# A change to a kernel

A Trainium2 kernel in raw Bass. Each change is traced through the code before it is run; then its result is given, and at the end why.

## The inputs

From the reference program:

~~~python
kernel_name = 'mk_conv_preact_d4_conv_nhwc192_1e7ddb'
~~~

The reference program's inputs, by name, type and shape:

~~~text
x: float32 [4, 64, 64, 192]
L0_conv_in_proj_weight: float32 [768, 192]
L0_conv_out_proj_weight: float32 [192, 384]
L0_conv_x_proj_weight: float32 [4, 44, 384]
L0_conv_dt_projs_weight: float32 [4, 384, 12]
L0_conv_dt_projs_bias: float32 [4, 384]
L0_conv_A_logs: float32 [1536, 16]
L0_conv_Ds: float32 [1536]
L0_conv_out_norm_weight: float32 [384]
L0_conv_out_norm_bias: float32 [384]
L1_conv_in_proj_w: float32 [768, 192]
L1_conv_conv_w: float32 [384, 1, 3, 3]
L1_conv_conv_b: float32 [384]
L1_conv_x_proj_w: float32 [4, 44, 384]
L1_conv_dt_w: float32 [4, 384, 12]
L1_conv_dt_bias: float32 [4, 384]
L1_conv_A_logs: float32 [1536, 16]
L1_conv_Ds: float32 [1536]
L1_conv_ln_w: float32 [384]
L1_conv_ln_b: float32 [384]
L1_conv_out_proj_w: float32 [192, 384]
L2_conv_in_proj_w: float32 [768, 192]
L2_conv_conv_w: float32 [384, 1, 3, 3]
L2_conv_conv_b: float32 [384]
L2_conv_x_proj_weight: float32 [4, 128, 384]
L2_conv_dt_projs_weight: float32 [4, 384, 96]
L2_conv_dt_projs_bias: float32 [4, 384]
L2_conv_A_logs: float32 [1536, 16]
L2_conv_Ds: float32 [1536]
L2_conv_ln_gamma: float32 [384]
L2_conv_ln_beta: float32 [384]
L2_conv_out_proj_w: float32 [192, 384]
L3_conv_in_proj_w: float32 [768, 192]
L3_conv_conv_w: float32 [3, 3, 1, 384]
L3_conv_conv_b: float32 [384]
L3_conv_x_proj_weight: float32 [4, 44, 384]
L3_conv_dt_projs_weight: float32 [4, 384, 12]
L3_conv_dt_projs_bias: float32 [4, 384]
L3_conv_A_logs: float32 [1536, 16]
L3_conv_Ds: float32 [1536]
L3_conv_ln_gamma: float32 [384]
L3_conv_ln_beta: float32 [384]
L3_conv_out_proj_w: float32 [192, 384]
~~~

## The kernel

This version passes the check below. Parts that the changes do not touch are left out, as marked.

~~~python
import numpy as np
import concourse.bass as bass
from concourse import mybir
from contextlib import ExitStack
F32 = mybir.dt.float32
ALU = mybir.AluOpType
ACT = mybir.ActivationFunctionType
AX = mybir.AxisListType
P = 128
IMAGES, H, W = 4, 64, 64
L = H * W
DM, DI, NS, K = 192, 384, 16, 4
GROUPS = 32
CB = 96
NCB = DM // CB
NDB = DI // P
# ... lines 17 to 27 stand in the diff
GN_EPS = 1e-5
LN_EPS = (1e-6, 1e-6, 1e-5, 1e-5)
# ... lines 30 to 52 stand in the diff
        a_neg = sb("a_neg", [P, K, NDB, NS])
        dsum = sb("dsum", [P, NDB])
        gn_mean = sb("gn_mean", [CB, NCB])
        gn_chan = sb("gn_chan", [CB, NCB, 2])
        gn_dev = sb("gn_dev", [CB, NCB])
        gn_sum = sb("gn_sum", [CB, NCB])
        gn_rstd = sb("gn_rstd", [CB, NCB])
        gn_bias = sb("gn_bias", [CB, NCB])
# ... lines 61 to 85 stand in the diff
        out_w = regB[:, o:o + NDB * DM].rearrange("p (d c) -> p d c", d=NDB); o += NDB * DM
        tap_w = regB[:, o:o + PE_TAPS * NDB * P].rearrange("p (k d j) -> p k d j", k=PE_TAPS, d=NDB)
        xn = spare[0:CB, 0:2 * NCB * T].rearrange("p (q c t) -> p q c t", q=2, c=NCB)
# ... lines 89 to 95 left out
        ps = ctx.enter_context(nc.psum_tensor("ps", [P, 8, T], F32))
        xd_dram = [nc.dram_tensor(f"xd_{l}", (K, NCH, RANK[l] + 2 * NS, T), F32).ap() for l in range(3)]
        x_dram = nc.dram_tensor("x_keep", (CB, NCB, L), F32).ap()
        sems = [ctx.enter_context(nc.semaphore(f"s{i}")) for i in range(32)]
        all_sems = range(sems[0].num, sems[-1].num + 1)
        assert [s.num for s in sems] == list(all_sems)
# ... lines 102 to 107 left out
        def in_order(view, k, d, n):
            at = n if k < 2 else n * -1 + (NCH - 1)
            v = view[:, d, :]
            if k % 2 == 0:
                return v[:, bass.ds(at * T, T)]
            return v.rearrange("p (h w) -> p w h", w=W)[:, bass.ds(at * RW, RW), :]
        def as_chunk(tile, k):
            return tile if k % 2 == 0 else tile.rearrange("p (w h) -> p w h", h=H)
        with nc.Block(no_gpsimd_drain=True) as block:
            loaded, = sems[:1]
# ... lines 118 to 130 stand in the diff
             bias_made, tap_made, border, xn_made, in_mm, pad_made, cv_mm, cv_step,
             cv_used, act_own, dve_own, a_made) = sems[:24]
            weights = 32 if last else 64
# ... lines 134 to 137 left out
            with nc.Block(no_gpsimd_drain=True) as block:
                @block.sync
                def _(sp):
                    if l == 0:
                        for h, loaded in enumerate((x_half0, x_half1)):
                            at = slice(h * L // 2, (h + 1) * L // 2)
                            sp.dma_start(xT[:, :, at], image_of(x_in, b)[:, :, at]).then_inc(loaded, 16)
                    sp.dma_start(in_w, w_in[l]).then_inc(in_loaded, 16)
                    sp.dma_start(vec[:], vecs[l]).then_inc(w_ready, 16)
                    sp.dma_start(out_w, w_out[l]).then_inc(w_ready, 16)
# ... lines 148 to 154 stand in the diff
                    if l == 0:
                        sp.wait_ge(x_half0, 16)
                        sp.wait_ge(x_half1, 16)
                    sp.wait_ge(in_loaded, 16)
                    sp.wait_ge(w_ready, weights)
                @block.gpsimd
                def _(pool):
# ... lines 162 to 168 left out
                def _(dve):
# ... lines 170 to 172 left out
                    if l == 0:
                        for h, loaded in enumerate((x_half0, x_half1)):
                            dve.wait_ge(loaded, 16)
                            with dve.Fori(0, NCH // 2) as j:
                                chunk_stats(j + h * (NCH // 2), stats_made)
                        dve.wait_ge(stats_made, NCH * NCB)
# ... lines 179 to 183 left out
                    nc.vector.tensor_scalar(gn_mean[:], ps[0:CB, 6, 0:NCB], -1.0, None,
                                            ALU.mult).then_inc(mean_made, 1)
# ... lines 186 to 290 left out
                def _(pe):
# ... lines 292 to 300 left out
                    with pe.Fori(0, NCH // 2) as j:
                        for q in range(2):
                            c = j * 2 + q
                            pe.wait_ge(xn_made, c * NCB + NCB)
# ... lines 305 to 327 left out
                                        start=tap == 0, stop=tap == PE_TAPS - 1)
                                last_mm.then_inc(cv_mm, 1)
            nc.all_engine_barrier(sems_to_clear=all_sems)
# ... lines 331 to 384 stand in the diff
                            sp.wait_ge(xd_mm, k * NCH + NCH)
# ... lines 386 to 404 stand in the diff
                    def project_x(k, n, bank):
                        if k > 1:
                            pe.wait_ge(xw_loaded, (k - 1) * 16)
                        for d in range(NDB):
                            mm = nc.tensor.matmul(as_chunk(ps[0:M, bank, :], k),
                                                  xp_w[:, k % 2, d, 0:M], in_order(u, k, d, n),
# ... lines 411 to 507 stand in the diff
                    for d in range(NDB):
                        nc.scalar.activation(skip_w[:, d, :], ident[:], ACT.Copy,
                                             scale=dsum[:, d:d + 1])
                    with act.Fori(0, NCH // 2) as j:
                        for q in range(2):
                            n = j * 2 + q
                            act.wait_ge(xd_mm, n + 1)
# ... lines 515 to 632 stand in the diff
            last = l == 3
            (in_loaded, x_half0, x_half1, out_loaded, ys_half, ys_made, ss_half, ss_made,
             stats_made, x_out, xn_made, in_mm, z_made, y_made, mean_mm, yc_made, sq_made, var_mm,
             ln_made, rs_made, yn_made, aff_made, gate_made, out_mm, res_made) = sems[:25]
            XN_FREE, Z_FREE, YC_FREE, RES_FREE = 2, 2, 2, 2
            PAIRS = NCH // 2
            with nc.Block(no_gpsimd_drain=True) as block:
                @block.sync
                def _(sp):
                    if not last:
                        kept = image_of(x_in, b) if l == 0 else x_dram
                        sp.dma_start(in_w, w_in[l]).then_inc(in_loaded, 16)
                        for h, loaded in enumerate((x_half0, x_half1)):
                            at = slice(h * L // 2, (h + 1) * L // 2)
                            sp.dma_start(xT[:, :, at], kept[:, :, at]).then_inc(loaded, 16)
                        sp.dma_start(out_w, w_out[l]).then_inc(out_loaded, 16)
                        for loaded in (in_loaded, x_half0, x_half1, out_loaded):
                            sp.wait_ge(loaded, 16)
# ... lines 651 to 655 left out
                def _(pe):
# ... lines 657 to 659 left out
                    with pe.Fori(0, NCH // 2) as j:
                        for q in range(2):
                            c = j * 2 + q
                            pe.wait_ge(xn_made, c * NCB + NCB)
                            pe.wait_ge(z_made, c + 1)
                            for d in range(NDB):
                                for cb in range(NCB):
                                    mm = nc.tensor.matmul(
# ... lines 668 to 840 left out
                def _(pool):
# ... lines 842 to 855 left out
                    def gate(p):
                        for c in (2 * p, 2 * p + 1):
                            pool.wait_ge(aff_made, c * NDB + NDB)
                            nc.gpsimd.tensor_tensor(yc[:, c % 4], yc[:, c % 4],
                                                    u[:, :, bass.ds(c * T, T)],
                                                    ALU.mult).then_inc(gate_made, 1)
# ... lines 862 to 875 left out
def _blocks(a, blocks, axis):
    s = a.shape
    a = a.reshape(s[:axis] + (blocks, s[axis] // blocks) + s[axis + 1:])
    return np.ascontiguousarray(np.moveaxis(a, axis + 1, 0))
def kernel(**inputs):
# ... lines 881 to 883 left out
    names = (
        dict(i="in_proj_weight", o="out_proj_weight", x="x_proj_weight", t="dt_projs_weight",
             tb="dt_projs_bias", w="out_norm_weight", b="out_norm_bias"),
        dict(i="in_proj_w", o="out_proj_w", x="x_proj_w", t="dt_w", tb="dt_bias", w="ln_w", b="ln_b"),
        dict(i="in_proj_w", o="out_proj_w", x="x_proj_weight", t="dt_projs_weight",
             tb="dt_projs_bias", w="ln_gamma", b="ln_beta"),
        dict(i="in_proj_w", o="out_proj_w", x="x_proj_weight", t="dt_projs_weight",
             tb="dt_projs_bias", w="ln_gamma", b="ln_beta"),
    )
    arrays = {
# ... lines 894 to 899 stand in the diff
    }
    zeros = np.zeros
    for l, n in enumerate(names):
        def of(key):
            return a[f"L{l}_conv_{key}"]
        arrays[f"w_in{l}"] = _blocks(of(n["i"]).T, NCB, 0)
        arrays[f"w_out{l}"] = _blocks(of(n["o"]).T, NDB, 0)
# ... lines 907 to 913 stand in the diff
        if l == 0:
            taps, cb = zeros((P, NDB, TAPS), np.float32), zeros((P, NDB), np.float32)
# ... lines 916 to 922 stand in the diff
    nc = bacc.Bacc("TRN2", target_bir_lowering=False, num_devices=1,
                   dynamic_dma_scratch_size=1024)
# ... lines 925 to 931 stand in the diff
    r = run_bass_kernel_spmd(nc, [{name + "_in": v for name, v in arrays.items()}], core_ids=[0])
    got = np.asarray(r.results[0]["x_out"])
    return np.ascontiguousarray(got.transpose(0, 3, 2, 1)).reshape(IMAGES, H, W, DM)
~~~

## The check

Each version is built for the chip and then run in the instruction-level simulator with its race detector on. The run must end, and the outputs must be finite and agree with the reference within bounds. A version can fail by a data race, a semaphore race, a deadlock, NaN or inf, wrong values, a read of memory that it has not written, or a refusal by the build. The simulator fills memory that was never written with NaN and refuses most reads of bytes that still belong to an earlier tile.

## Change 1, to the kernel above

~~~diff
--- before.py
+++ after.py
@@ -17,11 +17,15 @@
 T = 512
 NCH = L // T
 RW = T // W
-SG = 4
-NG = NS // SG
-ITEMS = NG * NDB
+PAIRS = NS // 2
 RING = 4
-TP = T + 2
+ROWS, RT = 2, 64
+QS = T // (ROWS * RT)
+PE_LAG, PE_Y = 3, 4
+PE_Z, PE_XD, PE_BT, PE_TR = 0, 2, 1, 5
+ACT_IN, ACT_LOG, ACT_XD, ACT_Y, ACT_TR = 0, 1, 3, 4, 6
+DVE_DT, DVE_DIAG = 1, (2, 3)
+POOL_DTU = 1
 PW = W + 2
 TAPS = 9
 PE_TAPS = 4
@@ -30,23 +34,26 @@
 RANK = (12, 12, 96)
 MAX_LOG = 83.0
 LN_SLACK = 2.0 ** -23
-V_DTB = 0
-V_D = V_DTB + K * NDB
+V_D = 0
 V_ALOG = V_D + K * NDB
 V_LNW = V_ALOG + K * NDB * NS
 V_LNB = V_LNW + NDB
 V_CB = V_LNB + NDB
 V_TAP = V_CB + NDB
 V_ALL = V_TAP + NDB * TAPS
+B_SCAN = (2 * RING + 4 + 2 + 1 + 2 + 1 + 1 + 3 + 1) * T
+B_OUT = NCB * 2 * DI + NDB * DM + 2 * NDB * T + 2 * T + NCB * NCH * 6
+B_ALL = max(B_SCAN, B_OUT)
 def wait(eng, sem, value):
     if not (isinstance(value, int) and value <= 0):
         eng.wait_ge(sem, value)
-def build(nc, x_in, ident_in, group_in, ones_in, w_in, w_out, w_xp, w_dt, vecs, out):
+def build(nc, x_in, ident_in, fold_in, group_in, ones_in, w_in, w_out, w_xp, w_dt, vecs, out):
     ctx = ExitStack()
     with ctx:
         def sb(name, shape):
             return ctx.enter_context(nc.sbuf_tensor(name, shape, F32))
         ident = sb("ident", [P, P])
+        fold = sb("fold", [P, RT])
         group_mean = sb("group_mean", [CB, CB])
         chan_mean = sb("chan_mean", [P, P])
         vec = sb("vec", [P, V_ALL])
@@ -61,25 +68,30 @@
         ln_eps = sb("ln_eps", [P, 1])
         gn_eps = sb("gn_eps", [CB, 1])
         xp_w = sb("xp_w", [P, 2, NDB, P])
-        dt_w = sb("dt_w", [CB, 2, DI])
+        dt_w = sb("dt_w", [P, 2, DI])
         u = sb("u", [P, NDB, L])
         pad = sb("pad", [P, NDB, PW * PW])
         y_acc = pad[:, :, 0:L]
         skip_w = pad[:, :, L:L + P]
-        regA = sb("regA", [P, 2 * 2 * SG * T + RING * SG * TP])
-        regB = sb("regB", [P, 2 * 2 * NDB * T + T + 2 * 2 * T + 2 * SG * TP])
+        regA = sb("regA", [P, 2 * QS * PAIRS * 2 * RT + NS * T])
+        regB = sb("regB", [P, B_ALL])
         xT = regA[0:CB, 0:NCB * L].rearrange("p (c t) -> p c t", c=NCB)
         spare = regA[:, NCB * L:2 * NCB * L]
-        bc = regA[:, 0:4 * SG * T].rearrange("p (q b n t) -> p q b n t", q=2, b=2, n=SG)
-        ring = regA[:, 4 * SG * T:].rearrange("p (r n t) -> p r n t", r=RING, n=SG)
-        runs = slice(1, 1 + T)
         o = 0
-        dt = regB[:, o:o + 2 * NDB * T].rearrange("p (q d t) -> p q d t", q=2, d=NDB); o += 2 * NDB * T
-        dtu = regB[:, o:o + 2 * NDB * T].rearrange("p (q d t) -> p q d t", q=2, d=NDB); o += 2 * NDB * T
+        diag = regA[:, o:o + 2 * QS * PAIRS * 2 * RT].rearrange("p (c q g t) -> p c q g t", c=2, q=QS, g=PAIRS); o += 2 * QS * PAIRS * 2 * RT
+        c_all = regA[:, o:o + NS * T].rearrange("p (g s t) -> p g s t", g=PAIRS, s=2)
+        o = 0
+        dt = regB[:, o:o + 2 * T].rearrange("p (q t) -> p q t", q=2); o += 2 * T
+        dtu = regB[:, o:o + T]; o += T
+        dtuT = regB[:, o:o + 2 * T].rearrange("p (u q d) -> p u q d", u=2, q=QS); o += 2 * T
         dts = regB[:, o:o + T]; o += T
-        sp_t = regB[:, o:o + 4 * T].rearrange("p (q s t) -> p q s t", q=2, s=2); o += 4 * T
-        decays = regB[:, o:o + 2 * SG * TP].rearrange("p (q s t) -> p q s t", q=2, s=SG)
-        xd_sb2 = regB[:, 0:2 * T].rearrange("p (q t) -> p q t", q=2)
+        brow = regB[0:NS, o:o + T]; o += T
+        sp_t = regB[:, o:o + 3 * T].rearrange("p (s t) -> p s t", s=3); o += 3 * T
+        xd_out = regB[:, o:o + T]; o += T
+        decays = regB[:, o:o + 4 * T].rearrange("p (q s t) -> p q s t", q=2, s=2); o += 4 * T
+        ring = regB[:, o:o + 2 * RING * T].rearrange("p (r s t) -> p r s t", r=RING, s=2); o += 2 * RING * T
+        assert o == B_SCAN
+        xd_sb2 = dt
         carry = sb("carry", [P, NDB, NS])
         o = 0
         in_w = regB[0:CB, o:o + NCB * 2 * DI].rearrange("p (c e) -> p c e", c=NCB); o += NCB * 2 * DI
@@ -118,13 +130,16 @@
             @block.sync
             def _(sp):
                 sp.dma_start(ident[:], ident_in).then_inc(loaded, 16)
+                sp.dma_start(fold[:], fold_in).then_inc(loaded, 16)
                 sp.dma_start(group_mean[:], group_in).then_inc(loaded, 16)
                 sp.dma_start(chan_mean[:], ones_in).then_inc(loaded, 16)
-                sp.wait_ge(loaded, 48)
+                sp.wait_ge(loaded, 64)
             @block.vector
             def _(dve):
                 nc.vector.memset(gn_eps[:], GN_EPS)
         nc.all_engine_barrier(sems_to_clear=all_sems)
+        def chunk_of(k, n, half_n):
+            return k, n, half_n, k * NCH + n
         def norm_conv(l, b):
             conv, last = l > 0, l == 3
             (x_half0, x_half1, stats_made, in_loaded, w_ready, x_saved, sum_made, sum_mm, mean_made, sq_made, var_mm, rstd_made,
@@ -148,7 +163,7 @@
                     if not last:
                         M = RANK[l] + 2 * NS
                         sp.dma_start(xp_w[:, :, :, 0:M], w_xp[l][:, 0:2]).then_inc(w_ready, 16)
-                        sp.dma_start(dt_w[0:RANK[l]], w_dt[l][:, 0:2]).then_inc(w_ready, 16)
+                        sp.dma_start(dt_w[0:RANK[l] + 1], w_dt[l][:, 0:2]).then_inc(w_ready, 16)
                     if l in (1, 2):
                         sp.dma_start(x_dram, xT).then_inc(x_saved, 16)
                         sp.wait_ge(x_saved, 16)
@@ -331,54 +346,65 @@
         def scan(l):
             R = RANK[l]
             M = R + 2 * NS
-            (bc_q0, bc_q1, dts_loaded, padded, xd_mm, xd_copied, xd_pre, xd_stored, z_mm, z_read,
-             sp_abs, sp_exp, sp_ready, sp_half, dt_made, dtu_made, b_made, a_made, scanned,
-             carried, g_made, y_mm, y_kept, xw_loaded, dw_loaded) = sems[:25]
-            bc_loaded = (bc_q0, bc_q1)
-            Y_BANK, X_BANK = 4, 7
-            PADS = 4
+            (c_q0, c_q1, c_q2, c_q3, dts_loaded, brow_loaded, ones_set, xd_mm, xd_copied, xd_pre, xd_stored,
+             z_mm, sp_abs, sp_exp, sp_ln, sp_half, dt_made, dtu_made, tr_mm, dtT_made, bt_mm, diag_made,
+             a_made, b_made, scanned, carried, g_made, y_mm, y_kept, xw_loaded, dw_loaded) = sems[:31]
+            c_loaded = (c_q0, c_q1, c_q2, c_q3)
+            Y_BANK, Z_BANK, T_BANK = 4, 6, 7
             PRE_FREE = 2
             COPIED = PRE_FREE + NCH
-            PE_Z = 0
-            ACT_SP = (3, 5, 7)
-            DVE_SP = (5, 7, 9)
-            POOL_SP = (None, 8, 10)
-            PE_XD, ACT_XD = 5, 10
-            PE_Y = 3 * NDB
-            ACT_Y = (2, 3, 4)
-            def chunk(k, n, half):
-                return k, n, half, k * NCH + n
+            LAST = chunk_of(K - 1, NCH - 1, NCH // 2 - 1)
             def chunks(eng, step):
                 for k in range(K):
-                    before = chunk(k - 1, NCH - 1, NCH // 2 - 1) if k else None
-                    after = chunk(k + 1, 0, 0) if k + 1 < K else None
-                    step(chunk(k, 0, 0), before, chunk(k, 1, 0), 0)
+                    before = chunk_of(k - 1, NCH - 1, NCH // 2 - 1) if k else None
+                    after = chunk_of(k + 1, 0, 0) if k + 1 < K else None
+                    step(chunk_of(k, 0, 0), before, chunk_of(k, 1, 0), 0)
                     with eng.Fori(0, NCH // 2 - 1) as j:
-                        c = [chunk(k, j * 2 + i, j + i // 2) for i in range(4)]
+                        c = [chunk_of(k, j * 2 + i, j + i // 2) for i in range(4)]
                         step(c[1], c[0], c[2], 1)
                         step(c[2], c[1], c[3], 0)
-                    step(chunk(k, NCH - 1, NCH // 2 - 1), chunk(k, NCH - 2, NCH // 2 - 1), after, 1)
+                    step(chunk_of(k, NCH - 1, NCH // 2 - 1), chunk_of(k, NCH - 2, NCH // 2 - 1), after, 1)
             def xd_of(k, n):
                 return xd_dram[l][k][bass.ds(n, 1)].rearrange("o m t -> (o m) t")
-            def make_dtu(eng, c, d, par):
-                k, n, _, S = c
-                eng.wait_ge(dt_made, S * NDB + d + 1)
-                eng.tensor_tensor(as_chunk(dtu[:, par, d, :], k), as_chunk(dt[:, par, d, :], k),
-                                  in_order(u, k, d, n), ALU.mult).then_inc(dtu_made, 1)
+            def behind(this, before, d, g, lag):
+                at = d * PAIRS + g - lag
+                c = this if at >= 0 else before
+                return c and (c, *divmod(at % (NDB * PAIRS), PAIRS))
+            def following(this, after, d):
+                return (this, d + 1) if d + 1 < NDB else after and (after, 0)
+            def unit(c, d):
+                return c[3] * NDB + d
+            def half(c, d, g):
+                return (c[3] * NDB + d) * PAIRS + g
+            def par_of(c, par, this, d):
+                return (par + (c is not this) + d) % 2
             with nc.Block(no_gpsimd_drain=True) as block:
                 @block.sync
                 def _(sp):
-                    def load_dts(c):
+                    def load_rows(c):
                         k, n, _, S = c
                         wait(sp, z_mm, NDB * S)
+                        wait(sp, bt_mm, S)
                         sp.dma_start(dts[0:R], xd_of(k, n)[0:R]).then_inc(dts_loaded, 16)
+                        for i in range(ROWS):
+                            src = xd_of(k, n)[R:R + NS, i * (T // ROWS):(i + 1) * (T // ROWS)]
+                            sp.dma_start(brow.rearrange("m (q i r) -> m i q r", i=ROWS, q=QS)[:, i],
+                                         src.rearrange("m (q r) -> m q r", q=QS)).then_inc(brow_loaded, 16)
+                    def load_c(c, h):
+                        k, n, _, _ = c
+                        src = xd_of(k, n)[R + NS + 4 * h:R + NS + 4 * h + 4].rearrange("(g s) t -> g s t", s=2)
+                        sp.dma_start(c_all[:, 2 * h:2 * h + 2], src.partition_broadcast(P)
+                                     ).then_inc(c_loaded[h], 16)
                     sp.sem_inc(xd_pre, 16 * PRE_FREE)
                     for n in range(NCH):
                         sp.wait_ge(xd_copied, PRE_FREE + n + 1)
                         sp.wait_ge(xd_pre, (PRE_FREE + n) * 16)
                         sp.dma_start(xd_of(0, n), xd_sb2[0:M, n % 2, :]).then_inc(xd_pre, 16)
                     sp.wait_ge(xd_pre, (PRE_FREE + NCH) * 16)
-                    load_dts(chunk(0, 0, 0))
+                    sp.wait_ge(ones_set, 1)
+                    load_rows(chunk_of(0, 0, 0))
+                    for h in range(PAIRS // 2):
+                        load_c(chunk_of(0, 0, 0), h)
                     def step(this, before, after, par):
                         k, n, _, S = this
                         if isinstance(n, int) and n == 0 and 0 < k < K - 1:
@@ -386,19 +412,15 @@
                             sp.dma_start(xp_w[:, (k + 1) % 2, :, 0:M], w_xp[l][:, k + 1]
                                          ).then_inc(xw_loaded, 16)
                             sp.wait_ge(z_mm, NDB * k * NCH)
-                            sp.dma_start(dt_w[0:R, (k + 1) % 2], w_dt[l][:, k + 1]
+                            sp.dma_start(dt_w[0:R + 1, (k + 1) % 2], w_dt[l][:, k + 1]
                                          ).then_inc(dw_loaded, 16)
                         if after:
                             if after[0]:
                                 sp.wait_ge(xd_stored, (after[3] - NCH + 1) * 16)
-                            load_dts(after)
-                        for g in range(NG):
-                            wait(sp, b_made, (S * NG + g - 1) * NDB)
-                            wait(sp, g_made, (S * NG + g - 1) * NDB)
-                            src = xd_of(k, n)[R:M].rearrange("(b g n) t -> g b n t", b=2, g=NG)[g]
-                            for b in range(2):
-                                sp.dma_start(bc[:, g % 2, b], src[b].partition_broadcast(P)
-                                             ).then_inc(bc_loaded[g % 2], 16)
+                            load_rows(after)
+                            for h in range(PAIRS // 2):
+                                sp.wait_ge(g_made, half(this, NDB - 1, 2 * h + 1) + 1)
+                                load_c(after, h)
                     chunks(sp, step)
                 @block.tensor
                 def _(pe):
@@ -411,97 +433,141 @@
                                                   start=d == 0, stop=d == NDB - 1)
                         mm.then_inc(xd_mm, 1)
                     def project_dt(c, d):
-                        k, n, half, S = c
-                        wait(pe, z_read, (S - 1) * NDB + d + 1)
+                        k, n, _, S = c
+                        wait(pe, dt_made, unit(c, d))
                         if d == 0:
                             if k > 1:
                                 pe.wait_ge(dw_loaded, (k - 1) * 16)
                             pe.wait_ge(dts_loaded, (S + 1) * 16)
-                        nc.tensor.matmul(ps[:, d, :], dt_w[0:R, k % 2, d * P:(d + 1) * P],
-                                         dts[0:R], start=True, stop=True).then_inc(z_mm, 1)
+                        nc.tensor.matmul(ps[:, Z_BANK, :], dt_w[0:R + 1, k % 2, d * P:(d + 1) * P],
+                                         dts[0:R + 1], start=True, stop=True).then_inc(z_mm, 1)
+                    def turn_b(c):
+                        S = c[3]
+                        pe.wait_ge(brow_loaded, (S + 1) * ROWS * 16)
+                        for q in range(QS):
+                            mm = nc.tensor.matmul(ps[:, T_BANK, q * NS:(q + 1) * NS],
+                                                  brow[:, q * P:(q + 1) * P], ident[0:NS, 0:NS],
+                                                  start=True, stop=True)
+                        mm.then_inc(bt_mm, 1)
+                    def turn_dtu(c, d):
+                        pe.wait_ge(dtu_made, unit(c, d) + 1)
+                        for q in range(QS):
+                            mm = nc.tensor.transpose(ps[:, T_BANK, q * P:(q + 1) * P],
+                                                     dtu[:, q * P:(q + 1) * P],
+                                                     ident[:])
+                        mm.then_inc(tr_mm, 1)
+                    def inputs(c, d, g, up, cp):
+                        J = half(c, d, g)
+                        if g == 0:
+                            pe.wait_ge(dtT_made, unit(c, d) + 1)
+                        if d == 0:
+                            pe.wait_ge(diag_made, (c[3] + 1) * QS)
+                        wait(pe, scanned, 2 * (J - 1))
+                        for q in range(QS):
+                            for i in range(ROWS):
+                                at = slice(i * RT, (i + 1) * RT)
+                                mm = nc.tensor.matmul(ps[:, 2 * (g % 2) + i, q * 2 * RT:(q + 1) * 2 * RT],
+                                                      dtuT[at, up, q, :], diag[at, cp, q, g],
+                                                      start=True, stop=True)
+                        mm.then_inc(b_made, 1)
+                    def sums(c, d, g, up):
+                        k, n, _, S = c
+                        U, J = unit(c, d), half(c, d, g)
+                        bank = Y_BANK + up
+                        if g == 0:
+                            wait(pe, y_kept, U - 1)
+                        if g == PE_Y:
+                            if k == 0:
+                                w, src = skip_w[:, d, :], u
+                            else:
+                                w, src = ident[:], y_acc
+                                pe.wait_ge(y_kept, U - NDB + 1)
+                            nc.tensor.matmul(as_chunk(ps[:, bank, :], k), w,
+                                             in_order(src, k, d, n), start=False, stop=False)
+                        pe.wait_ge(g_made, J + 1)
+                        for s in range(2):
+                            mm = nc.tensor.matmul(ps[:, bank, :], ident[:], ring[:, g % RING, s],
+                                                  start=g == 0 and s == 0,
+                                                  stop=g == PAIRS - 1 and s == 1)
+                        mm.then_inc(y_mm, 1)
                     with pe.Fori(0, NCH // 2) as j:
                         for q in range(2):
                             n = j * 2 + q
                             pe.wait_ge(xd_copied, n + 1)
                             project_x(0, n, 3 + 4 * q)
-                    for d in range(NDB):
-                        project_dt(chunk(0, 0, 0), d)
+                    first = chunk_of(0, 0, 0)
+                    pe.wait_ge(xd_copied, COPIED)
+                    turn_b(first)
+                    project_dt(first, 0)
+                    pe.wait_ge(diag_made, QS)
+                    turn_dtu(first, 0)
                     def step(this, before, after, par):
                         k, n, _, S = this
-                        for i in range(ITEMS):
-                            g, d = divmod(i, NDB)
-                            if after and i == PE_Z:
-                                for dn in range(NDB):
-                                    project_dt(after, dn)
-                            if i == PE_XD and k + 1 < K:
-                                pe.wait_ge(xd_copied, S + COPIED)
-                                project_x(k + 1, n, X_BANK)
-                            if g == 0:
-                                wait(pe, y_kept, (S - 1) * NDB + d + 1)
-                            if i - d == PE_Y:
-                                if k == 0:
-                                    w, src = skip_w[:, d, :], u
-                                else:
-                                    w, src = ident[:], y_acc
-                                    pe.wait_ge(y_kept, S * NDB)
-                                nc.tensor.matmul(as_chunk(ps[:, Y_BANK + d, :], k), w,
-                                                 in_order(src, k, d, n), start=False, stop=False)
-                            pe.wait_ge(g_made, S * ITEMS + i + 1)
-                            for s in range(SG):
-                                mm = nc.tensor.matmul(ps[:, Y_BANK + d, :], ident[:],
-                                                      ring[:, i % RING, s, runs],
-                                                      start=g == 0 and s == 0,
-                                                      stop=g == NG - 1 and s == SG - 1)
-                            mm.then_inc(y_mm, 1)
+                        for d in range(NDB):
+                            nxt = following(this, after, d)
+                            for g in range(PAIRS):
+                                inputs(this, d, g, (par + d) % 2, par)
+                                if (old := behind(this, before, d, g, PE_LAG)):
+                                    sums(*old, par_of(old[0], par, this, old[1]))
+                                if nxt and g == PE_Z:
+                                    project_dt(*nxt)
+                                if d == 0 and g == PE_XD and k + 1 < K:
+                                    pe.wait_ge(dtT_made, unit(this, 0) + 1)
+                                    project_x(k + 1, n, T_BANK)
+                                if d == 1 and g == PE_BT and after:
+                                    pe.wait_ge(dtT_made, unit(this, 1) + 1)
+                                    turn_b(after)
+                                if nxt and g == PE_TR:
+                                    if d == 0 and k + 1 < K:
+                                        pe.wait_ge(xd_copied, COPIED + S + 1)
+                                    elif d == 1 and after:
+                                        pe.wait_ge(diag_made, (S + 2) * QS)
+                                    pe.wait_ge(dtT_made, unit(this, d) + 1)
+                                    turn_dtu(*nxt)
                     chunks(pe, step)
+                    for g in range(PAIRS - PE_LAG, PAIRS):
+                        sums(LAST, NDB - 1, g, (1 + NDB - 1) % 2)
                 @block.scalar
                 def _(act):
-                    def softplus(c, d, part, par):
+                    def softplus_in(c, d):
+                        U = unit(c, d)
+                        act.wait_ge(z_mm, U + 1)
+                        wait(act, dt_made, U)
+                        nc.scalar.activation(sp_t[:, 0], ps[:, Z_BANK, :], ACT.Relu).then_inc(sp_abs, 1)
+                        nc.scalar.activation(sp_t[:, 1], ps[:, Z_BANK, :], ACT.Abs).then_inc(sp_abs, 1)
+                    def softplus_log(c, d):
+                        U = unit(c, d)
+                        act.wait_ge(sp_abs, 2 * U + 2)
+                        nc.scalar.activation(ps[:, Z_BANK, :], sp_t[:, 1], ACT.Exp,
+                                             scale=-1.0).then_inc(sp_exp, 1)
+                        act.wait_ge(sp_exp, U + 1)
+                        nc.scalar.activation(sp_t[:, 2], ps[:, Z_BANK, :], ACT.Ln,
+                                             bias=1.0).then_inc(sp_ln, 1)
+                    def keep_turned(c, d, up):
+                        U = unit(c, d)
+                        act.wait_ge(tr_mm, U + 1)
+                        wait(act, b_made, (U - 1) * PAIRS)
+                        nc.scalar.activation(dtuT[:, up].rearrange("p q d -> p (q d)"), ps[:, T_BANK, :],
+                                             ACT.Copy).then_inc(dtT_made, 1)
+                    def keep_last(c, d, g):
+                        act.wait_ge(scanned, 2 * half(c, d, g) + 2)
+                        nc.scalar.activation(carry[:, d, 2 * g:2 * g + 2],
+                                             ring[:, g % RING, :, T - 1 if c[0] < 2 else 0],
+                                             ACT.Copy).then_inc(carried, 1)
+                    def make_decays(c, d, g, up):
+                        J = half(c, d, g)
+                        if g == 0:
+                            act.wait_ge(dt_made, unit(c, d) + 1)
+                        wait(act, scanned, 2 * (J - 1))
+                        for s in range(2):
+                            nc.scalar.activation(
+                                decays[:, g % 2, s], dt[:, up, :], ACT.Exp,
+                                scale=a_neg[:, c[0], d, 2 * g + s:2 * g + s + 1]).then_inc(a_made, 1)
+                    def keep_y(c, d, up):
                         k, n, _, S = c
-                        t = sp_t[:, (par + d) % 2]
-                        bias = vec[:, V_DTB + k * NDB + d:V_DTB + k * NDB + d + 1]
-                        z = S * NDB + d
-                        if part == 0:
-                            act.wait_ge(z_mm, z + 1)
-                            wait(act, dt_made, z - 1)
-                            if d == 0:
-                                wait(act, xd_stored, ((K - 1) * NCH if k == K - 1 and not (
-                                    isinstance(n, int) and n == 0) else S - 1) * 16)
-                            nc.scalar.activation(t[:, 0, :], ps[:, d, :], ACT.Abs,
-                                                 bias=bias).then_inc(sp_abs, 1)
-                            nc.scalar.activation(dt[:, par, d, :], ps[:, d, :], ACT.Relu,
-                                                 bias=bias).then_inc(z_read, 1)
-                        elif part == 1:
-                            act.wait_ge(sp_abs, z + 1)
-                            nc.scalar.activation(t[:, 0, :], t[:, 0, :], ACT.Exp,
-                                                 scale=-1.0).then_inc(sp_exp, 1)
-                        else:
-                            act.wait_ge(sp_exp, z + 1)
-                            nc.scalar.activation(t[:, 1, :], t[:, 0, :], ACT.Ln,
-                                                 bias=1.0).then_inc(sp_ready, 1)
-                    def keep_last(c, i):
-                        g, d = divmod(i, NDB)
-                        act.wait_ge(padded, PADS + c[3] * ITEMS + i + 1)
-                        nc.scalar.activation(carry[:, d, g * SG:(g + 1) * SG],
-                                             ring[:, i % RING, :, T if c[0] < 2 else 1],
-                                             ACT.Copy).then_inc(carried, 1)
-                    def start_runs(c, i):
-                        k, n, _, S = c
-                        g, d = divmod(i, NDB)
-                        if isinstance(n, int) and n == 0:
-                            if S == 0 and i == 0:
-                                act.wait_ge(padded, PADS)
-                            last = decays[:, i % 2, :, 0]
-                        else:
-                            act.wait_ge(carried, (S - 1) * ITEMS + i + 1)
-                            last = carry[:, d, g * SG:(g + 1) * SG]
-                        nc.scalar.activation(ring[:, i % RING, :, 0 if k < 2 else TP - 1], last,
-                                             ACT.Copy).then_inc(padded, 1)
-                    def keep_y(c, d):
-                        k, n, _, S = c
-                        act.wait_ge(y_mm, S * ITEMS + ITEMS - NDB + d + 1)
+                        act.wait_ge(y_mm, half(c, d, PAIRS - 1) + 1)
                         nc.scalar.activation(in_order(y_acc, k, d, n),
-                                             as_chunk(ps[:, Y_BANK + d, :], k),
+                                             as_chunk(ps[:, Y_BANK + up, :], k),
                                              ACT.Copy).then_inc(y_kept, 1)
                     nc.scalar.preload_act_table_set("natural_log_exp_and_others")
                     act.sem_inc(xd_copied, PRE_FREE)
@@ -515,118 +581,122 @@
                             act.wait_ge(xd_pre, (n + 1) * 16)
                             nc.scalar.activation(xd_sb2[0:M, q, :], ps[0:M, 3 + 4 * q, :],
                                                  ACT.Copy).then_inc(xd_copied, 1)
-                    for d in range(NDB):
-                        for part in range(3):
-                            softplus(chunk(0, 0, 0), d, part, 0)
+                    first = chunk_of(0, 0, 0)
+                    softplus_in(first, 0)
+                    softplus_log(first, 0)
+                    keep_turned(first, 0, 0)
                     def step(this, before, after, par):
                         k, n, _, S = this
-                        for i in range(ITEMS):
-                            g, d = divmod(i, NDB)
-                            if g == 0:
-                                act.wait_ge(dt_made, S * NDB + d + 1)
-                            wait(act, scanned, S * ITEMS + i - 1)
-                            if i >= 2:
-                                keep_last(this, i - 2)
-                            elif before:
-                                keep_last(before, i - 2 + ITEMS)
-                            start_runs(this, i)
-                            for s in range(SG):
-                                nc.scalar.activation(
-                                    decays[:, i % 2, s, runs], dt[:, par, d, :], ACT.Exp,
-                                    scale=a_neg[:, k, d, g * SG + s:g * SG + s + 1]).then_inc(a_made, 1)
-                            if before and i in ACT_Y:
-                                keep_y(before, ACT_Y.index(i))
-                            if after:
-                                for dn, at in enumerate(ACT_SP):
-                                    if i - at in range(3):
-                                        softplus(after, dn, i - at, 1 - par)
-                            if k + 1 < K and i == ACT_XD:
-                                act.wait_ge(xd_mm, S + NCH + 1)
-                                act.wait_ge(dt_made, (S + 1) * NDB + 2)
-                                nc.scalar.activation(sp_t[0:M, par, 0, :], ps[0:M, X_BANK, :],
-                                                     ACT.Copy).then_inc(xd_copied, 1)
-                            if k + 1 < K and i == ACT_XD + 1:
-                                act.wait_ge(xd_copied, S + COPIED + 1)
-                                act.dma_start(xd_of(k + 1, n), sp_t[0:M, par, 0, :]).then_inc(xd_stored, 16)
+                        for d in range(NDB):
+                            nxt = following(this, after, d)
+                            np_ = nxt and par_of(nxt[0], par, this, nxt[1])
+                            for g in range(PAIRS):
+                                if (old := behind(this, before, d, g, 2)):
+                                    keep_last(*old)
+                                make_decays(this, d, g, (par + d) % 2)
+                                if nxt and g == ACT_IN:
+                                    softplus_in(*nxt)
+                                if nxt and g == ACT_LOG:
+                                    softplus_log(*nxt)
+                                if d == 0 and k + 1 < K and g == ACT_XD:
+                                    act.wait_ge(xd_mm, S + NCH + 1)
+                                    wait(act, xd_stored, S * 16)
+                                    nc.scalar.activation(xd_out[0:M], ps[0:M, T_BANK, :],
+                                                         ACT.Copy).then_inc(xd_copied, 1)
+                                if d == 0 and k + 1 < K and g == ACT_XD + 1:
+                                    act.wait_ge(xd_copied, COPIED + S + 1)
+                                    act.dma_start(xd_of(k + 1, n), xd_out[0:M]).then_inc(xd_stored, 16)
+                                if g == ACT_Y and (old := behind(this, before, d, 0, PAIRS)):
+                                    keep_y(old[0], old[1], par_of(old[0], par, this, old[1]))
+                                if nxt and g == ACT_TR:
+                                    keep_turned(*nxt, np_)
                     chunks(act, step)
-                    end = chunk(K - 1, NCH - 1, NCH // 2 - 1)
-                    for i in (ITEMS - 2, ITEMS - 1):
-                        act.wait_ge(scanned, end[3] * ITEMS + i + 1)
-                        keep_last(end, i)
-                    for d in range(NDB):
-                        keep_y(end, d)
+                    for g in (PAIRS - 2, PAIRS - 1):
+                        keep_last(LAST, NDB - 1, g)
+                    keep_y(LAST, NDB - 1, NDB % 2)
                 @block.vector
                 def _(dve):
-                    def guard(c, d, par):
-                        t = sp_t[:, (par + d) % 2]
-                        dve.wait_ge(sp_ready, c[3] * NDB + d + 1)
-                        nc.vector.scalar_tensor_tensor(t[:, 1, :], t[:, 1, :], LN_SLACK, t[:, 0, :],
+                    def make_dt(c, d, up):
+                        U = unit(c, d)
+                        dve.wait_ge(sp_ln, U + 1)
+                        nc.vector.scalar_tensor_tensor(ps[:, Z_BANK, :], sp_t[:, 2], LN_SLACK, ps[:, Z_BANK, :],
                                                        ALU.add, ALU.min).then_inc(sp_half, 1)
-                    def make_dt(c, d, par):
-                        t = sp_t[:, (par + d) % 2]
-                        dve.wait_ge(sp_half, c[3] * NDB + d + 1)
-                        nc.vector.tensor_tensor(dt[:, par, d, :], t[:, 1, :], dt[:, par, d, :],
+                        dve.wait_ge(sp_half, U + 1)
+                        wait(dve, a_made, 2 * PAIRS * (U - 1))
+                        nc.vector.tensor_tensor(dt[:, up, :], ps[:, Z_BANK, :], sp_t[:, 0],
                                                 ALU.add).then_inc(dt_made, 1)
+                    def make_diag(c, q, cp):
+                        S = c[3]
+                        dve.wait_ge(bt_mm, S + 1)
+                        wait(dve, b_made, (S - 1) * NDB * PAIRS)
+                        bt = ps[:, T_BANK, q * NS:(q + 1) * NS].rearrange("p (g o s) -> p g o s", o=1, s=2)
+                        eye = fold[:].rearrange("p (o t s) -> p o t s", o=1, s=1)
+                        nc.vector.tensor_tensor(diag[:, cp, q].rearrange("p g (t s) -> p g t s", s=2),
+                                                eye.to_broadcast([P, PAIRS, RT, 2]),
+                                                bt.to_broadcast([P, PAIRS, RT, 2]),
+                                                ALU.mult).then_inc(diag_made, 1)
+                    def scans(c, d, g):
+                        k, n, _, S = c
+                        J = half(c, d, g)
+                        b = ps[:, 2 * (g % 2):2 * (g % 2) + 2, :].rearrange("p i (t s) -> p s (i t)", s=2)
+                        dve.wait_ge(b_made, J + 1)
+                        wait(dve, y_mm, J - RING + 1)
+                        begun = isinstance(n, int) and n == 0
+                        if not begun:
+                            dve.wait_ge(carried, J - NDB * PAIRS + 1)
+                        for s in range(2):
+                            dve.wait_ge(a_made, 2 * J + s + 1)
+                            way = slice(None) if k < 2 else slice(None, None, -1)
+                            at = 2 * g + s
+                            nc.vector.tensor_tensor_scan(
+                                ring[:, g % RING, s, way], decays[:, g % 2, s, way], b[:, s, way],
+                                0.0 if begun else carry[:, d, at:at + 1], ALU.mult, ALU.add).then_inc(scanned, 1)
+                    def weigh(c, d, g):
+                        S = c[3]
                         if d == 0:
-                            make_dtu(dve, c, 0, par)
-                    def make_input(c, i, par):
-                        g, d = divmod(i, NDB)
-                        k, n, _, S = c
-                        if g == 0:
-                            dve.wait_ge(dtu_made, S * NDB + d + 1)
-                        if d == 0:
-                            dve.wait_ge(bc_loaded[g % 2], (S * 2 + g // 2 + 1) * 32)
-                        wait(dve, y_mm, S * ITEMS + i - RING + 1)
-                        nc.vector.tensor_tensor(
-                            ring[:, i % RING, :, runs], dtu[:, par, d:d + 1, :].to_broadcast([P, SG, T]),
-                            bc[:, g % 2, 0], ALU.mult).then_inc(b_made, 1)
-                    for edge in (0, TP - 1):
-                        nc.vector.memset(ring[:, :, :, edge], 0.0).then_inc(padded, 1)
-                        nc.vector.memset(decays[:, :, :, edge], 0.0).then_inc(padded, 1)
-                    for d in range(NDB):
-                        guard(chunk(0, 0, 0), d, 0)
-                        make_dt(chunk(0, 0, 0), d, 0)
-                    make_input(chunk(0, 0, 0), 0, 0)
+                            dve.wait_ge(c_loaded[g // 2], (S + 1) * 16)
+                        dve.wait_ge(carried, half(c, d, g) + 1)
+                        nc.vector.tensor_tensor(ring[:, g % RING], ring[:, g % RING], c_all[:, g],
+                                              ALU.mult).then_inc(g_made, 1)
+                    nc.vector.memset(dts[:], 1.0).then_inc(ones_set, 1)
+                    first = chunk_of(0, 0, 0)
+                    for q in range(QS):
+                        make_diag(first, q, 0)
+                    make_dt(first, 0, 0)
                     def step(this, before, after, par):
-                        k, n, _, S = this
-                        for i in range(ITEMS):
-                            g, d = divmod(i, NDB)
-                            dve.wait_ge(b_made, S * ITEMS + i + 1)
-                            dve.wait_ge(padded, PADS + S * ITEMS + i + 1)
-                            dve.wait_ge(a_made, (S * ITEMS + i + 1) * SG)
-                            h = ring[:, i % RING].rearrange("p n t -> p (n t)")
-                            decay = decays[:, i % 2].rearrange("p n t -> p (n t)")
-                            if k >= 2:
-                                h, decay = h[:, ::-1], decay[:, ::-1]
-                            nc.vector.tensor_tensor_scan(h, decay, h, 0.0, ALU.mult,
-                                                         ALU.add).then_inc(scanned, 1)
-                            if i + 1 < ITEMS:
-                                make_input(this, i + 1, par)
-                            elif after:
-                                make_input(after, 0, 1 - par)
-                            if after:
-                                for dn, at in enumerate(DVE_SP):
-                                    if i == at:
-                                        guard(after, dn, 1 - par)
-                                    if i == at + 1:
-                                        make_dt(after, dn, 1 - par)
+                        for d in range(NDB):
+                            nxt = following(this, after, d)
+                            for g in range(PAIRS):
+                                scans(this, d, g)
+                                if (old := behind(this, before, d, g, 1)):
+                                    weigh(*old)
+                                if nxt and g == DVE_DT:
+                                    make_dt(*nxt, par_of(nxt[0], par, this, nxt[1]))
+                                if d == 1 and after and g in DVE_DIAG:
+                                    for q in range(2):
+                                        make_diag(after, DVE_DIAG.index(g) * 2 + q, 1 - par)
                     chunks(dve, step)
+                    weigh(LAST, NDB - 1, PAIRS - 1)
                 @block.gpsimd
                 def _(pool):
-                    for d in range(1, NDB):
-                        make_dtu(pool, chunk(0, 0, 0), d, 0)
+                    def make_dtu(c, d, up):
+                        k, n, _, S = c
+                        U = unit(c, d)
+                        pool.wait_ge(dt_made, U + 1)
+                        wait(pool, tr_mm, U)
+                        at = in_order(u, k, d, n)
+                        at = (at.rearrange("p (i q r) -> p i q r", i=ROWS, q=QS) if k % 2 == 0 else
+                              at.rearrange("p (i q) r -> p i q r", i=ROWS))
+                        nc.gpsimd.tensor_tensor(dtu.rearrange("p (q i r) -> p i q r", i=ROWS, q=QS),
+                                                dt[:, up, :].rearrange("p (i q r) -> p i q r", i=ROWS, q=QS),
+                                                at, ALU.mult).then_inc(dtu_made, 1)
+                    make_dtu(chunk_of(0, 0, 0), 0, 0)
                     def step(this, before, after, par):
-                        S = this[3]
-                        for i in range(ITEMS):
-                            g, d = divmod(i, NDB)
-                            if d == 0:
-                                pool.wait_ge(bc_loaded[g % 2], (S * 2 + g // 2 + 1) * 32)
-                            pool.wait_ge(carried, S * ITEMS + i + 1)
-                            nc.gpsimd.tensor_tensor(ring[:, i % RING, :, runs],
-                                                    ring[:, i % RING, :, runs],
-                                                    bc[:, g % 2, 1], ALU.mult).then_inc(g_made, 1)
-                            if after and i in POOL_SP:
-                                make_dtu(pool, after, POOL_SP.index(i), 1 - par)
+                        for d in range(NDB):
+                            nxt = following(this, after, d)
+                            for g in range(PAIRS):
+                                if nxt and g == POOL_DTU:
+                                    make_dtu(*nxt, par_of(nxt[0], par, this, nxt[1]))
                     chunks(pool, step)
             nc.all_engine_barrier(sems_to_clear=all_sems)
         def out_proj(l, b):
@@ -894,6 +964,7 @@
         "x": np.ascontiguousarray(
             a["x"].reshape(-1, L, NCB, CB).transpose(0, 3, 2, 1))[:IMAGES],
         "ident": np.eye(P, dtype=np.float32),
+        "fold": np.tile(np.eye(RT, dtype=np.float32), (P // RT, 1)),
         "group_mean": np.kron(np.eye(CB * GROUPS // DM), np.full((DM // GROUPS,) * 2,
                               GROUPS / DM)).astype(np.float32),
         "chan_mean": np.full((P, P), 1.0 / DI, np.float32),
@@ -907,7 +978,8 @@
         if l < 3:
             arrays[f"w_xp{l}"] = np.ascontiguousarray(
                 _blocks(of(n["x"]), NDB, 2).transpose(0, 1, 3, 2))
-            arrays[f"w_dt{l}"] = np.ascontiguousarray(of(n["t"]).transpose(2, 0, 1))
+            arrays[f"w_dt{l}"] = np.ascontiguousarray(np.concatenate(
+                [of(n["t"]).transpose(2, 0, 1), of(n["tb"]).reshape(1, K, DI)], axis=0))
             skip = _blocks(of("Ds").reshape(K, DI), NDB, 1)
         else:
             skip = _blocks(of("Ds").reshape(DI, K).T, NDB, 1)
@@ -916,7 +988,7 @@
         else:
             cw = of("conv_w").reshape(TAPS, DI).T if l == 3 else of("conv_w").reshape(DI, TAPS)
             taps, cb = _blocks(cw, NDB, 0), _blocks(of("conv_b"), NDB, 0)
-        parts = (_blocks(of(n["tb"]), NDB, 1), skip, _blocks(of("A_logs").reshape(K, DI, NS), NDB, 1),
+        parts = (skip, _blocks(of("A_logs").reshape(K, DI, NS), NDB, 1),
                  _blocks(of(n["w"]), NDB, 0), _blocks(of(n["b"]), NDB, 0), cb, taps)
         arrays[f"vec{l}"] = np.ascontiguousarray(
             np.concatenate([p.reshape(P, -1) for p in parts], axis=1))
@@ -925,7 +997,7 @@
     ap = {name: nc.dram_tensor(name + "_in", v.shape, mybir.dt.from_np(v.dtype),
                                kind="ExternalInput").ap() for name, v in arrays.items()}
     out = nc.dram_tensor("x_out", (IMAGES, CB, NCB, L), F32, kind="ExternalOutput").ap()
-    build(nc, ap["x"], ap["ident"], ap["group_mean"], ap["chan_mean"],
+    build(nc, ap["x"], ap["ident"], ap["fold"], ap["group_mean"], ap["chan_mean"],
           [ap[f"w_in{l}"] for l in range(4)], [ap[f"w_out{l}"] for l in range(4)],
           [ap[f"w_xp{l}"] for l in range(3)], [ap[f"w_dt{l}"] for l in range(3)],
           [ap[f"vec{l}"] for l in range(4)], out)
~~~

### Trace

1. Hunks, in the diff's order.
 - Constants: PAIRS=8, ROWS=2, RT=64, QS=512/128=4, engine slots; V_DTB goes, B_ALL sizes regB.
 - `fold` [128,64] is added; dt_w grows to 128 partitions; regA holds diag and c_all; regB holds dt, dtu, dtuT, dts, brow, sp_t, xd_out, decays, ring.
 - Preamble: a fourth DMA, wait 64. `chunk_of` is hoisted.
 - norm_conv: dt_w load takes R+1 rows.
 - scan: 31 semaphores; banks 0-3 inputs, 4/5 y, 6 z, 7 shared; every engine rewritten.
 - Host: `fold`, bias row in w_dt, tb out of vec.

2. Space. diag is 2*4*8*128=8192 floats and c_all 16*512=8192, so regA is 16384, against 16416 before; `spare` ends at 2*2*4096=16384, exactly inside. B_SCAN=23*512=11776; the views are 2+1+2+1+1+3+1+4+8=23 T, so the assert holds. B_OUT=1536+576+3072+1024+96=6304. regB shrinks from 12816. Lines 89-95, which place the remaining regB views, are left out. The tuple unpacks 31 names from `sems[:31]`: c_q 4, through dw_loaded, counts to 31.

3. Token order. Does B meet dtu at the same token? brow viewed "m (q i r)" receives src i*256+q*64+r. make_dtu writes dtu as "(q i r)" from dt as "(i q r)": the same permutation. For odd k, `in_order` gives [P,8,64], and "(i q) r" makes 2x4x64, agreeing with w*64+h. The transpose of block q puts token (i,r) on partition i*64+r; turn_b puts B there too. diag[p,t,s]=fold[p,t]*B[p,2g+s], with fold two stacked eye(64). The matmul over partitions i*64..+64 yields dtu*B at column q*128+2t+s of bank 2*(g%2)+i. The scan reads "p i (t s) -> p s (i t)": i stride 512=256*2, so it merges, and time is i*256+q*64+t. Values agree.

4. Row tiles. The Trainium skill's PSUM page warns that two row tiles may not write one bank together. Here i selects both the row tile (partitions 0 or 64) and the bank, so the two never share one. Operand pairs start on the same partition. Each of these matmuls has start and stop both true, so clearing written-bits harms no open sum. The y group sits alone in bank 4 or 5, starting at g=0,s=0 and ending at g=7,s=1, with the skip matmul between as start=False.

5. Operand legality. make_diag has one PSUM input (bt) and one SBUF input. The scan has decays and carry in SBUF, b in PSUM. scalar_tensor_tensor takes one PSUM input and writes fp32 to PSUM. GpSimd touches only dtu, dt, u, all SBUF. ACT writes Exp to PSUM as fp32. All have at most three free dims.

6. First writers. dts is memset to 1.0 on all partitions, and SP waits `ones_set` before loading rows 0:R; row R stays 1 and multiplies the bias row that the host concatenates. For l=2, R+1=97 fits 128. Later k slots load `dt_w[0:R + 1, ...]`. carry is read only when not begun, after `carried >= J-24+1`, the same (d,g) one chunk earlier. ring is first written by scans. c_all is loaded by four DMAs with own semaphores. xd_sb2 aliases dt: make_dt follows sp_ln, z_mm, dts_loaded, and SP issued dts only after `xd_pre` reached 160, so the stores have read.

7. Bank 7 by hand. The prologue uses banks 3 and 7; turn_b waits COPIED=10. turn_b, then diag_made 4, then turn_dtu, then keep_turned gives dtT_made 1. Chunk 0: d=0,g=2 project_x waits dtT_made 1; ACT copies at g=3, xd_copied 11; turn_dtu(d=1) at g=5 waits 10+0+1=11. At d=1,g=1 turn_b waits dtT_made 2; DVE makes two diag blocks at g=2 and two at g=3, total 8; turn_dtu at g=5 waits (0+2)*4=8. At d=2 it waits dtT_made 3, and chunk 1's project_x waits 4. In k=3 there is no projection and only dtT_made is needed. Every write follows the last read.

8. Bank 6 and sp_t. project_dt for unit U waits dt_made U; softplus_in waits z_mm U+1 and dt_made U; Exp waits both sp_abs; Ln waits Exp; DVE waits sp_ln then sp_half. The buffers have one unit in flight, closed by dt_made.

9. Ring, decays, input banks. For J=8U+g, 8 is a multiple of both 2 and 4. Decays and inputs wait scanned 2(J-1): items through J-2 are done. scans waits y_mm J-3: item J-4 summed, which follows g_made, which follows carried. At J=5, decays wait 8 scans and the ring waits 2 sums. Closed.

10. Can the lags deadlock? DVE at J scans, then weigh(J-1) waits carried J. ACT gives that first thing in step J+1, after step J, whose decays need only scans J-2. PE at J sums J-3, weighed at DVE step J-2. keep_y at 8U+4 needs sums(8U-1), on PE at 8U+2, weighed at DVE step 8U, with its carry at ACT step 8U+1. Unit change: project at PE g=0, softplus ACT g=0,1, make_dt DVE g=1, Pool multiply, PE g=5, ACT g=6, inputs at next g=0. Each precedes its consumer. A question is turn_b at d=1,g=1: brow is issued after z_mm 3*(S+1), whose last projection is PE's d=1,g=0. It is before it, so this only stalls.

11. SP. load_c(after,h) waits weigh(this,2,2h+1); the last is DVE step d=0,g=0 of the next chunk, and c_loaded[3] is first wanted at weigh g=6. The next load_rows then waits z_mm reached at d=1,g=0. xd_stored: for S'=8 the wait is 16, the first store; ACT waits S*16 before reusing xd_out, so one store flies at once. brow's two DMAs share a semaphore, but the wait is for the whole 32(S+1), and the next pair follows bt_mm.

12. Two-slot buffers, and dtu with one slot. dt: a_made 16(U-1) covers unit U-2's decays; Pool's read of U-2 precedes b_made of U-1 through dtu_made, tr_mm, dtT_made. dtuT: b_made 8(U-1). dtu: tr_mm U. diag: b_made 24(S-1). par: 0,(1,0)x3,1, so (par+d)%2 is U's parity, and par_of adds one for a neighbour chunk.

13. y. sums g=0 waits y_kept U-1, freeing the bank of U-2. For k>0 at g=4 the wait is U-2, which keeps units through U-3; the last same-d unit of k-1, seen from n=0, is U-3. Exact. Tails: PE sums g=5,6,7; ACT keeps carries 6,7 and y with up 1; DVE weighs 7. No half is left over.

14. Removed parts. padded, its memsets, z_read and bc semaphores go with all their waits; no printed line still uses V_DTB, runs or SG. `PAIRS = NCH // 2` is local to out_proj and does not reach scan.

15. Weighing. No fault was found. The riskiest access is bank 7, written by three PE jobs and read by two engines; `pe.wait_ge(diag_made, (S + 2) * QS)` and the dtT_made and xd_copied waits close it. Remaining risk lies in the hidden regB views and builder rules for 64-row fp32 tiles. The forecast is a pass.

Verdict before the run: it passes the check (chance of passing: 83 in 100).

### Result

The version passed the check. It also gave the right result on a Trainium2 chip.

## Why change 1 passed

A near version failed with a semaphore race:

~~~text
SemaphoreRace: DVE (I-13259) waits for semaphore $100 s0 >= 48, which can be met by SP (I-436) (incremented it to 48) and also by SP (I-444) (incremented it to 64): on hardware the wait may pass after either.
~~~

From that version to this one:

~~~diff
--- before.py
+++ after.py
@@ -384,15 +384,16 @@
                     def load_rows(c):
                         k, n, _, S = c
+                        wait(sp, z_mm, NDB * S)
                         wait(sp, bt_mm, S)
+                        sp.dma_start(dts[0:R], xd_of(k, n)[0:R]).then_inc(dts_loaded, 16)
                         for i in range(ROWS):
                             src = xd_of(k, n)[R:R + NS, i * (T // ROWS):(i + 1) * (T // ROWS)]
                             sp.dma_start(brow.rearrange("m (q i r) -> m i q r", i=ROWS, q=QS)[:, i],
                                          src.rearrange("m (q r) -> m q r", q=QS)).then_inc(brow_loaded, 16)
-                        wait(sp, z_mm, NDB * S)
-                        sp.dma_start(dts[0:R], xd_of(k, n)[0:R]).then_inc(dts_loaded, 16)
-                    def load_c(c, g):
+                    def load_c(c, h):
                         k, n, _, _ = c
-                        src = xd_of(k, n)[R + NS + 2 * g:R + NS + 2 * g + 2]
-                        sp.dma_start(c_all[:, g], src.partition_broadcast(P)).then_inc(c_loaded[g % 4], 16)
+                        src = xd_of(k, n)[R + NS + 4 * h:R + NS + 4 * h + 4].rearrange("(g s) t -> g s t", s=2)
+                        sp.dma_start(c_all[:, 2 * h:2 * h + 2], src.partition_broadcast(P)
+                                     ).then_inc(c_loaded[h], 16)
                     sp.sem_inc(xd_pre, 16 * PRE_FREE)
                     for n in range(NCH):
@@ -403,7 +404,6 @@
                     sp.wait_ge(ones_set, 1)
                     load_rows(chunk_of(0, 0, 0))
-                    for g in range(PAIRS):
-                        wait(sp, c_loaded[g % 4], g // 4 * 16)
-                        load_c(chunk_of(0, 0, 0), g)
+                    for h in range(PAIRS // 2):
+                        load_c(chunk_of(0, 0, 0), h)
                     def step(this, before, after, par):
                         k, n, _, S = this
@@ -419,7 +419,7 @@
                                 sp.wait_ge(xd_stored, (after[3] - NCH + 1) * 16)
                             load_rows(after)
-                            for g in range(PAIRS):
-                                sp.wait_ge(g_made, half(this, NDB - 1, g) + 1)
-                                load_c(after, g)
+                            for h in range(PAIRS // 2):
+                                sp.wait_ge(g_made, half(this, NDB - 1, 2 * h + 1) + 1)
+                                load_c(after, h)
                     chunks(sp, step)
                 @block.tensor
@@ -655,5 +655,5 @@
                         S = c[3]
                         if d == 0:
-                            dve.wait_ge(c_loaded[g % 4], (S * 2 + g // 4 + 1) * 16)
+                            dve.wait_ge(c_loaded[g // 2], (S + 1) * 16)
                         dve.wait_ge(carried, half(c, d, g) + 1)
                         nc.vector.tensor_tensor(ring[:, g % RING], ring[:, g % RING], c_all[:, g],
~~~

The easiest place to break is the count on `c_loaded`. In the near version `c_loaded[g % 4]` served both row pair g and row pair g+4. For S=1, `weigh(after, 0, 0)` waited (1*2+0+1)*16=48. SP's second load on that semaphore waited only for `g_made` of `half(this, NDB - 1, 4) + 1`, a product that DVE forms before it reaches that wait. SP could therefore issue both loads first; the message shows 48 and 64, by I-436 and I-444, both able to meet I-13259's wait. Likely these are the g=0 and g=4 loads for S=1.

Here each semaphore gets one DMA per chunk, four rows wide: `c_loaded[h]` and `(S + 1) * 16`. The next increment of that semaphore follows `sp.wait_ge(g_made, half(this, NDB - 1, 2 * h + 1) + 1)`. That product comes after `weigh(this, 0, 2h)` on DVE's one queue, whose wait used the current count, so no later load can meet it. The deciding rule comes from the message; the Trainium skill's DMA page agrees that two DMAs in flight on one semaphore can fill a wait early. The near version's prologue did pace its second loads by `wait(sp, c_loaded[g % 4], ...)`; its steady loop did not.

The trace in hindsight. Steps 6 and 11 decided it: "four DMAs with own semaphores" and the `g_made` gate before each `load_c(after, h)`. Neither asked whether a later increment could meet an earlier `c_loaded` wait, the fault the near version had.

Step 7 is false at "In k=3 there is no projection and only dtT_made is needed": while `after` exists, k=3 still runs `turn_b` at d=1 and `turn_dtu` there waits `diag_made`, (S+2)*4. The closing stands, because those waits are printed.

Step 2 left open lines 89 to 95, and step 15 the builder's rules for 64-row tiles; the build and the chip run settle both for this version.

To carry over. When several DMAs per round feed one semaphore, check that every later increment of it is ordered after the consumer's wait for the earlier count, or after the increments which that wait counts; one load per semaphore per round, gated by a result that follows that wait, meets this.
